# A change to a kernel

A Trainium2 kernel in raw Bass. Each change is traced through the code before it is run; then its result is given, and at the end why.

## The inputs

From the reference program:

~~~python
kernel_name = 'mk_recurrent_d1_jaxref_r8_037b91'
~~~

The reference program's inputs, by name, type and shape:

~~~text
L0_attn_hidden_states: float32 [1, 2048, 128]
L0_attn_Wq: float32 [128, 1024]
L0_attn_Wk: float32 [128, 1024]
L0_attn_Wv: float32 [128, 1024]
L0_attn_Wo: float32 [1024, 128]
L0_attn_rel_bias_emb: float32 [32, 16]
L0_ffn_Wr: float32 [128, 8]
L0_ffn_br: float32 [8]
L0_ffn_W1: float32 [8, 128, 512]
L0_ffn_b1: float32 [8, 512]
L0_ffn_W2: float32 [8, 512, 128]
L0_ffn_b2: float32 [8, 128]
~~~

## The kernel

This version passes the check below. Parts that the changes do not touch are left out, as marked.

~~~python
import concourse.bass as bass
from concourse import mybir
from contextlib import ExitStack
P = 128
S, D = 2048, 128
H, DK = 16, 64
NT = S // P
CH = 512
NC = S // CH
TC = CH // P
E, FF = 8, 512
NJ = FF // P
NPAIR = H // 2
NEAR = 3 * P
SAT = 91
BODY = 2 * NC
NUNIT = NPAIR * NC
NITER = NUNIT // BODY
RING = 8
EPS = 1e-5
F32, F32R, F16 = mybir.dt.float32, mybir.dt.float32r, mybir.dt.float16
ALU = mybir.AluOpType
ACT = mybir.ActivationFunctionType
AX = mybir.AxisListType.X
def need(eng, sem, value):
    if not isinstance(value, int) or value > 0:
        eng.wait_ge(sem, value)
def raw(ap):
    return ap.bitcast(F32)
def prepare(nc, x, emb, onehot, ident_c, wr, br, xh, xl, ident, vec, tabs, gates_d):
    with ExitStack() as ctx:
        t_ = lambda name, shape, dt=F32: ctx.enter_context(nc.sbuf_tensor(name, shape, dt))
        s_ = lambda name: ctx.enter_context(nc.semaphore(name))
        ps = [ctx.enter_context(nc.psum_tensor(f"pp{i}", [P, CH], F32)) for i in range(8)]
# ... lines 35 to 75 left out
                def link(ins):
                    done[0] += 1
                    ins.then_inc(chain, 1)
                    dve.wait_ge(chain, done[0])
# ... lines 80 to 136 left out
            def _(act):
                act.wait_ge(var_ready, 1)
                nc.scalar.activation(sd[:, :], va[:, :], ACT.Sqrt).then_inc(sd_ready, 1)
                for c in range(NC):
                    act.wait_ge(xt_ready, c + 1)
                    nc.scalar.activation(xh[:, c * CH:(c + 1) * CH], ps[c][:, :], ACT.Copy).then_inc(xh_ready, 1)
                act.wait_ge(mm_ready, 1)
                nc.scalar.activation(ex[:, :, :], ex[:, :, :], ACT.Exp).then_inc(ex_ready, 1)
# ... lines 145 to 171 left out
def experts(nc, w1, b1, w2, b2, xh, xl, gates_d, moe_d):
    with ExitStack() as ctx:
        t_ = lambda name, shape, dt=F32: ctx.enter_context(nc.sbuf_tensor(name, shape, dt))
        s_ = lambda name: ctx.enter_context(nc.semaphore(name))
        hp = [ctx.enter_context(nc.psum_tensor(f"hp{i}", [P, CH], F32)) for i in range(NJ)]
        yp = [ctx.enter_context(nc.psum_tensor(f"yp{i}", [P, CH], F32)) for i in range(2)]
# ... lines 178 to 192 left out
        def loop(eng, body):
            body(0, True, False)
            with eng.Fori(1, E // 2 - 1) as it:
                body(it, False, False)
            body(E // 2 - 1, False, True)
        with nc.Block() as block:
            @block.sync
            def _(sp):
                def body(it, first, last):
                    for b in range(2):
                        e = it * 2 + b
                        need(sp, yg_ready, (e - 1) * NC)
                        sp.dma_start(w1r[:, b, :], w1[bass.ds(e, 1), :, :].rearrange("e d h -> d (e h)")).then_inc(loaded[b], 16)
                        sp.dma_start(w2r[:, b, :, :], w2[bass.ds(e, 1), :, :].rearrange("e (j p) o -> p (e j) o", p=P)).then_inc(loaded[b], 16)
                        sp.dma_start(b1s[:, b, :], b1[bass.ds(e, 1), :].rearrange("e (j p) -> p (e j)", p=P), allow_slow_non_contiguous=True).then_inc(loaded[b], 16)
                        sp.dma_start(b2s[:, b, :], b2[bass.ds(e, 1), :].rearrange("e p -> p e"), allow_slow_non_contiguous=True).then_inc(loaded[b], 16)
                        g = bass.AP(tensor=gates_d.tensor, offset=e * S, ap=[[0, P], [1, S]])
                        sp.dma_start(gb[:, b, :], g).then_inc(gload[b], 16)
# ... lines 211 to 217 left out
            def _(pool):
                nc.gpsimd.memset(fT[:, :], 0.0).then_inc(sum_done, 1)
                def add(n, c):
                    pool.wait_ge(yg_ready, n + 1)
                    pool.wait_ge(sum_done, n + 1)
                    nc.gpsimd.tensor_tensor(fT[:, c * CH:(c + 1) * CH], fT[:, c * CH:(c + 1) * CH],
                                            yg[:, c % 2, :], ALU.add).then_inc(sum_done, 1)
                def body(it, first, last):
                    for b in range(2):
                        e = it * 2 + b
                        need(pool, yp_ready, (e - 1) * NC)
                        w2f = w2r[:, b, :, :].rearrange("p j o -> p (j o)")
                        pool.wait_ge(hi_split, e * 2 + 2)
                        nc.gpsimd.tensor_tensor(w1l[:, b, :], w1r[:, b, :], raw(w1h[:, b, :]), ALU.subtract).then_inc(split, 1)
                        nc.gpsimd.tensor_tensor(w2l[:, b, :], w2f, raw(w2h[:, b, :]), ALU.subtract).then_inc(split, 1)
                        for c in range(NC):
                            if not (first and b == 0):
                                add((e - 1) * NC + c, c)
                loop(pool, body)
# ... lines 237 to 239 left out
            def _(pe):
                def up(it, b, c):
                    e = it * 2 + b
                    n = e * NC + c
                    if c == 0:
                        pe.wait_ge(split, e * 2 + 1)
                    for j in range(NJ):
                        need(pe, h32_ready, (n - 1) * NJ + j + 1)
                        w = slice(j * P, (j + 1) * P)
                        xs = slice(c * CH, (c + 1) * CH)
                        nc.tensor.matmul(hp[j][:, :], w1h[:, b, w], xh[:, xs], start=True, stop=False)
                        nc.tensor.matmul(hp[j][:, :], w1l[:, b, w], xh[:, xs], start=False, stop=False)
                        nc.tensor.matmul(hp[j][:, :], w1h[:, b, w], xl[:, xs], start=False, stop=True).then_inc(hp_ready, 1)
                def down(it, b, c):
                    n = (it * 2 + b) * NC + c
                    if c == 0:
                        pe.wait_ge(split, (it * 2 + b) * 2 + 2)
                    need(pe, yg_ready, n - 1)
                    for j in range(NJ):
                        pe.wait_ge(h_ready, n * NJ + j + 1)
                        w = slice(j * P, (j + 1) * P)
                        nc.tensor.matmul(yp[c % 2][:, :], w2h[:, b, w], hh[:, c % 2, j, :], start=j == 0, stop=False)
                        nc.tensor.matmul(yp[c % 2][:, :], w2l[:, b, w], hh[:, c % 2, j, :], start=False, stop=False)
                        last = nc.tensor.matmul(yp[c % 2][:, :], w2h[:, b, w], hl[:, c % 2, j, :], start=False, stop=j == NJ - 1)
                    last.then_inc(yp_ready, 1)
                def body(it, first, last):
                    for b in range(2):
                        for c in range(NC):
                            up(it, b, c)
                            if c:
                                down(it, b, c - 1)
                            elif b:
                                down(it, 0, NC - 1)
                            elif not first:
                                down(it - 1, 1, NC - 1)
                loop(pe, body)
                down(E // 2 - 1, 1, NC - 1)
            @block.scalar
            def _(act):
                def split_high(it, b):
                    act.wait_ge(loaded[b], (it + 1) * 64)
                    need(act, yp_ready, (it * 2 + b - 1) * NC)
                    nc.scalar.activation(w1h[:, b, :], w1r[:, b, :], ACT.Copy).then_inc(hi_split, 1)
                    nc.scalar.activation(w2h[:, b, :], w2r[:, b, :, :].rearrange("p j o -> p (j o)"),
                                         ACT.Copy).then_inc(hi_split, 1)
                split_high(0, 0)
                def body(it, first, last):
                    for b in range(2):
                        e = it * 2 + b
                        for c in range(NC):
                            if c == 2 and not (last and b):
                                split_high(it + b, 1 - b)
                            n = e * NC + c
                            for j in range(NJ):
                                act.wait_ge(hp_ready, n * NJ + j + 1)
                                need(act, h_ready, (n - 2) * NJ + j + 1)
                                nc.scalar.activation(h32[:, c % 2, j, :], hp[j][:, :], ACT.Relu,
                                                     bias=b1s[:, b, j:j + 1]).then_inc(h32_ready, 1)
                loop(act, body)
            @block.vector
            def _(dve):
                def halves(it, b, c):
                    n = (it * 2 + b) * NC + c
                    for j in range(NJ):
                        dve.wait_ge(h32_ready, n * NJ + j + 1)
                        if j == 0:
                            need(dve, yp_ready, n - 1)
                        nc.vector.tensor_copy(hh[:, c % 2, j, :], h32[:, c % 2, j, :]).then_inc(hh_ready, 1)
                        dve.wait_ge(hh_ready, n * NJ + j + 1)
                        nc.vector.tensor_tensor(hl[:, c % 2, j, :], h32[:, c % 2, j, :],
                                                raw(hh[:, c % 2, j, :]), ALU.subtract).then_inc(h_ready, 1)
                def gated(it, b, c):
                    e = it * 2 + b
                    n = e * NC + c
                    if c == 0:
                        dve.wait_ge(gload[b], (it + 1) * 16)
                        dve.wait_ge(loaded[b], (it + 1) * 64)
                    dve.wait_ge(yp_ready, n + 1)
                    need(dve, sum_done, n)
                    nc.vector.scalar_tensor_tensor(out=yg[:, c % 2, :], in0=yp[c % 2][:, :], scalar=b2s[:, b, 0:1],
                                                   in1=gb[:, b, c * CH:(c + 1) * CH], op0=ALU.add,
                                                   op1=ALU.mult).then_inc(yg_ready, 1)
                def body(it, first, last):
                    for b in range(2):
                        for c in range(NC):
                            halves(it, b, c)
                            if c:
                                gated(it, b, c - 1)
                            elif b:
                                gated(it, 0, NC - 1)
                            elif not first:
                                gated(it - 1, 1, NC - 1)
                loop(dve, body)
                gated(E // 2 - 1, 1, NC - 1)
def near_columns(r):
    start = (r - 1) * P
    lo = max(start if r <= 1 else start + P - SAT + 1, 0)
    hi = min(start + 2 * P + SAT - 1 if r <= 1 else start + NEAR, CH)
    return slice(lo, hi), slice(lo - start, hi - start)
def chunks_of(s):
    full = 2 * TC * NC
    return list(range(min(s * full // 14, full), min((s + 1) * full // 14, full)))
def attention(nc, wq, wk, wv, wo, tabs, mask_c, xh, xl, ident, moe_d, silu_d, sT):
    with ExitStack() as ctx:
        t_ = lambda name, shape, dt=F32: ctx.enter_context(nc.sbuf_tensor(name, shape, dt))
        s_ = lambda name: ctx.enter_context(nc.semaphore(name))
        bank = lambda name: ctx.enter_context(nc.psum_tensor(name, [P, CH], F32))
        SM = [bank("SM0"), bank("SM1")]
        ST = [bank("ST0"), bank("ST1")]
        CT = [bank("CT0"), bank("CT1")]
        MV = bank("MV")
        MP = bank("MP")
        Q1 = [t_(f"Q1{h}", [P, S], F32R) for h in range(2)]
        Q2 = [t_(f"Q2{h}", [P, S], F32R) for h in range(2)]
        K1 = [[t_(f"K1{b}{h}", [P, S], F32R) for h in range(2)] for b in range(2)]
        K2 = [[t_(f"K2{b}{h}", [P, S], F32R) for h in range(2)] for b in range(2)]
        V = [t_(f"V{b}", [P, NT, 2 * DK]) for b in range(2)]
        PR = t_("PR", [P, RING, CH])
        Z = t_("Z", [P, 2, 2, CH])
        rz = t_("rz", [P, CH])
        TR = t_("TR", [P, 2, NEAR])
        TH = t_("TH", [P, 2, 2, 2, NEAR], F32R)
        TL = t_("TL", [P, 2, 2, 2, NEAR], F16)
        TM = t_("TM", [P, 2, 2, 2, NEAR], F32R)
        far = t_("far", [P, 2, 2, 2])
        fd = t_("fd", [P, 2])
        fm = t_("fm", [P, 2, 2, NT, NC])
        WR, WH, WL = t_("WR", [P, 3 * P]), t_("WH", [P, 2, 3 * P], F32R), t_("WL", [P, 2, 3 * P], F32R)
        WO = t_("WO", [P, 2, D])
        identr, ident16 = t_("identr", [P, P], F32R), t_("ident16", [P, P], F16)
        ones = t_("ones", [P, DK])
        mask = t_("mask", [P, NT, NC])
        mx, mxb, nm = t_("mx", [P, 2, TC, NC]), t_("mxb", [P, 2, TC, NC]), t_("nm", [P, 2, TC])
        w_loaded, t_loaded, c_loaded = s_("w_loaded"), s_("t_loaded"), s_("c_loaded")
        wo_loaded = [s_("wo_loaded0"), s_("wo_loaded1")]
        q_copied = [s_("q_copied0"), s_("q_copied1")]
        k_copied = [s_("k_copied0"), s_("k_copied1")]
        const_ready, wh_ready, wl_ready, tab_ready = s_("const_ready"), s_("wh_ready"), s_("wl_ready"), s_("tab_ready")
        mp_ready, hi_ready, mp_free = s_("mp_ready"), s_("hi_ready"), s_("mp_free")
        sm_ready, mx_ready, nm_ready = s_("sm_ready"), s_("mx_ready"), s_("nm_ready")
        mt_ready, rows_ready = s_("mt_ready"), s_("rows_ready")
        st_ready, exp_ready, pv_done, z_done = s_("st_ready"), s_("exp_ready"), s_("pv_done"), s_("z_done")
        zb_ready, ctx_ready, wo_ready, sum_ready = s_("zb_ready"), s_("ctx_ready"), s_("wo_ready"), s_("sum_ready")
        chain = s_("dve_chain")
        moe_loaded, moe_exp, silu_ready, silu_stored = s_("moe_loaded"), s_("moe_exp"), s_("silu_ready"), s_("silu_stored")
        job_list = {0: [("q", 13, 0)],
                    1: [("q", 5, 0), ("k", 7, 0), ("v", 9, 0), ("k", 11, 1), ("v", 13, 1)],
                    2: [("q", 5, 0), ("k", 7, 2), ("v", 9, 2), ("k", 11, 3), ("v", 13, 3)],
                    3: [("q", 13, 0)]}
        start_jobs = [("k", c) for c in range(4)] + [("v", c) for c in range(4)] + [("q", 0), ("q", 1)]
        start_banks = [ST[0], ST[1], CT[0], CT[1], MP, MV, SM[0], SM[1]]
        start_maxima = [SM[0], SM[1], CT[0], CT[1]]
        def jobs_before(l):
            full = [k for m in range(l) for k, _, _ in job_list[m % NC]]
            return len(full), sum(k != "v" for k in full)
        JOBS, HIGHS = jobs_before(BODY)
        def jobs(it, l, last):
            n, m = jobs_before(l)
            n, m = n + 10 + it * JOBS, m + 6 + it * HIGHS
            out = []
            for kind, slot, c in job_list[l % NC]:
                if last and (l >= NC and kind != "q" or l + 2 >= BODY):
                    continue
                out.append((kind, slot, c, n, m))
                n, m = n + 1, m + (kind != "v")
            return out
        def loop(eng, body):
            body(0, True, False)
            with eng.Fori(1, NITER - 1) as it:
                body(it, False, False)
            body(NITER - 1, False, True)
        with nc.Block() as block:
            @block.sync
            def _(sp):
                sp.dma_start(mask[:, :, :], mask_c).then_inc(c_loaded, 16)
                def weights(p):
                    cols = bass.ds(p * P, P)
                    for n, w in enumerate((wq, wk, wv)):
                        sp.dma_start(WR[:, n * P:(n + 1) * P], w[:, cols]).then_inc(w_loaded, 16)
                def table(p, h):
                    for a in range(2):
                        sp.dma_start(TR[:, a, :], tabs[a][bass.ds(p * 2 + h, 1), :, :].rearrange("h p n -> p (h n)")
                                     ).then_inc(t_loaded, 16)
                def load_wo(p, b):
                    sp.dma_start(WO[:, b, :], wo[bass.ds(p * P, P), :]).then_inc(wo_loaded[b], 16)
                def copy_q(u, m):
                    sp.wait_ge(hi_ready, m + 1)
                    for h in range(2):
                        cs = slice(u * CH, (u + 1) * CH)
                        sp.dma_start(raw(Q1[h][DK:P, cs]), raw(Q1[h][0:DK, cs])).then_inc(q_copied[u % 2], 16)
                def copy_k(b, c, m):
                    sp.wait_ge(hi_ready, m + 1)
                    for h in range(2):
                        cs = slice(c * CH, (c + 1) * CH)
                        sp.dma_start(raw(K2[b][h][0:DK, cs]), raw(K1[b][h][0:DK, cs])).then_inc(k_copied[b], 16)
                weights(0)
                table(0, 0)
                load_wo(0, 0)
                sp.wait_ge(tab_ready, 1)
                table(0, 1)
                for c in range(NC):
                    copy_k(0, c, c)
                for u in range(2):
                    copy_q(u, NC + u)
                def body(it, first, last):
                    for l in range(BODY):
                        b, u = l // NC, l % NC
                        p = it * 2 + b
                        more = not (last and b)
                        if u == 0 and more:
                            sp.wait_ge(wl_ready, p + 1)
                            weights(p + 1)
                            sp.wait_ge(tab_ready, p * 2 + 2)
                            table(p + 1, 0)
                        if u == 1 and more:
                            sp.wait_ge(wo_ready, it * BODY + l - 1)
                            load_wo(p + 1, 1 - b)
                        if u == 2 and more:
                            sp.wait_ge(tab_ready, p * 2 + 3)
                            table(p + 1, 1)
                        if first and l < NC:
                            need(sp, wo_ready, l)
                            sp.dma_start(rz[:, :], moe_d[:, u * CH:(u + 1) * CH]).then_inc(moe_loaded, 16)
                        for kind, _, c, _, m in jobs(it, l, last):
                            if kind == "k":
                                copy_k(1 - b, c, m)
                            elif kind == "q":
                                copy_q((u + 2) % NC, m)
                        if first and l < NC:
                            sp.wait_ge(silu_ready, l + 1)
                            sp.dma_start(silu_d[:, u * CH:(u + 1) * CH], rz[:, :]).then_inc(silu_stored, 16)
# ... lines 471 to 473 left out
            def _(pool):
# ... lines 475 to 481 left out
                def body(it, first, last):
                    for l in range(BODY):
                        g = it * BODY + l
                        z = Z[:, l % 2, :, :]
                        tile = lambda k: PR[:, 2 * k % RING:2 * k % RING + 2, :]
                        for s in range(1, NT):
                            pool.wait_ge(exp_ready, g * 2 * NT + 2 * s + 2)
                            if s == 1:
                                need(pool, zb_ready, g - 1)
                                a = tile(0)
                            else:
                                pool.wait_ge(z_done, g * (NT - 1) + s - 1)
                                a = z
# ... lines 495 to 497 left out
            def _(pe):
                def split_product(out, a, b, first=True, last=True):
                    nc.tensor.matmul(out, a[0], b[0], start=first, stop=False)
                    nc.tensor.matmul(out, a[1], b[0], start=False, stop=False)
                    return nc.tensor.matmul(out, a[0], b[1], start=False, stop=last)
                def project(kind, b, c, n, out=MP, behind=1):
                    need(pe, mp_free, n - behind + 1)
                    if kind == "v":
                        w = slice(2 * P, 3 * P)
                        for i in range(TC):
                            xs = slice((c * TC + i) * P, (c * TC + i + 1) * P)
                            last = split_product(out[:, i * P:(i + 1) * P], (xh[:, xs], xl[:, xs]),
                                                 (WH[:, b, w], WL[:, b, w]))
                    else:
                        w = slice(0, P) if kind == "q" else slice(P, 2 * P)
                        xs = slice(c * CH, (c + 1) * CH)
                        last = split_product(out[:, :], (WH[:, b, w], WL[:, b, w]), (xh[:, xs], xl[:, xs]))
                    last.then_inc(mp_ready, 1)
                def maxima(n0, b, u, m, banks=SM):
                    h, t, c = m // (TC * NC), m // NC % TC, m % NC
                    need(pe, mx_ready, n0 + m - len(banks) + 1)
                    T = u * TC + t
                    out = banks[m % len(banks)]
                    r = T - c * TC
                    near = -1 <= r <= TC
                    last = nc.tensor.matmul(out[:, :], Q1[h][:, T * P:(T + 1) * P], K1[b][h][:, c * CH:(c + 1) * CH],
                                            start=True, stop=not near)
                    if near:
                        cols, of_table = near_columns(r)
                        last = nc.tensor.matmul(out[:, cols], identr[:, :], TM[:, b, h, int(r <= 1), of_table],
                                                start=False, stop=True)
                    last.then_inc(sm_ready, 1)
                def ready_for_maxima(p, u, g, n_job):
                    pe.wait_ge(mp_free, n_job + 1)
                    pe.wait_ge(q_copied[u % 2], (p * 2 + u // 2 + 1) * 32)
                    if u == 0:
                        pe.wait_ge(tab_ready, p * 2 + 2)
                def turn(g):
                    pe.wait_ge(nm_ready, g + 1)
                    need(pe, sum_ready, g - 1)
                    for h in range(2):
                        last = nc.tensor.transpose(MV[0:TC, h * P:(h + 1) * P], nm[:, h, :], ident[:, :])
                    last.then_inc(mt_ready, 1)
                def scores(g, b, u, s, h):
# ... lines 542 to 544 left out
                    near = -1 <= r <= TC
                    nc.tensor.matmul(ST[h][:, :], K1[b][h][:, ks], Q1[h][:, qs], start=True, stop=False)
                    last = nc.tensor.matmul(ST[h][:, :], K2[b][h][0:DK + TC, ks], Q2[h][0:DK + TC, qs],
                                            start=False, stop=not near)
                    if near:
                        side, (cols, of_table) = int(r > 1), near_columns(r)
                        nc.tensor.matmul(ST[h][:, cols], identr[:, :], TH[:, b, h, side, of_table],
                                         start=False, stop=False)
                        last = nc.tensor.matmul(ST[h][:, cols], ident16[:, :], TL[:, b, h, side, of_table],
                                                start=False, stop=True)
                    last.then_inc(st_ready, 1)
                def values(g, b, par, s, after_silu=False):
                    pe.wait_ge(exp_ready, g * 2 * NT + 2 * s + 2)
                    if s == 0:
                        need(pe, ctx_ready, g - 1)
                        if after_silu:
                            pe.wait_ge(silu_ready, g)
                    for h in range(2):
                        rows = slice(h * DK, (h + 1) * DK)
                        last = nc.tensor.matmul(CT[par][rows, :], V[b][:, s, rows], PR[:, (2 * s + h) % RING, :],
                                                start=s == 0, stop=s == NT - 1)
                    last.then_inc(pv_done, 1)
                def sums(g, par):
                    pe.wait_ge(z_done, (g + 1) * (NT - 1))
                    pe.wait_ge(rows_ready, g + 1)
                    for h in range(2):
                        last = nc.tensor.matmul(MV[h * DK:(h + 1) * DK, :], ones[:, :], Z[:, par, h, :],
                                                start=True, stop=True)
                    last.then_inc(zb_ready, 1)
                def output(g, b, it):
                    pe.wait_ge(ctx_ready, g + 1)
                    pe.wait_ge(wo_loaded[b], (it + 1) * 16)
                    nc.tensor.matmul(MV[:, :], WO[:, b, :], rz[:, :], start=True, stop=True).then_inc(wo_ready, 1)
                pe.wait_ge(wl_ready, 1)
                for n, (kind, c) in enumerate(start_jobs):
                    project(kind, 0, c, n, start_banks[n % 8], 8)
                ready_for_maxima(0, 0, 0, 9)
                for m in range(2 * TC * NC):
                    maxima(0, 0, 0, m, start_maxima)
                turn(0)
                def body(it, first, last):
                    for l in range(BODY):
                        b, u = l // NC, l % NC
                        g, p = it * BODY + l, it * 2 + b
                        nb, nu = (l + 1) % BODY // NC, (l + 1) % NC
                        lb, lit = ((l - 1) % BODY) // NC, it if l else it - 1
                        final = last and l == BODY - 1
                        todo = {slot: (kind, c, n) for kind, slot, c, n, _ in jobs(it, l, last)}
                        pe.wait_ge(rows_ready, g + 1)
                        if u == 0:
                            pe.wait_ge(k_copied[b], (it + 1) * 32 * NC)
                        if not final:
                            q_job = [n for kind, _, _, n, _ in jobs(it, l - 1, last) if kind == "q"][0] if l else 9 + it * JOBS
                            ready_for_maxima(it * 2 + (l + 1) // NC, nu, g + 1, q_job)
                        for s in range(NT):
                            chunks = [] if final else chunks_of(s)
                            for h in range(2):
                                scores(g, b, u, s, h)
                                for m in chunks[h:h + 1]:
                                    maxima((g + 1) * 2 * TC * NC, nb, nu, m)
                            if s:
                                values(g, b, l % 2, s - 1, first and 1 <= l <= NC)
                            elif not (first and l == 0):
                                values(g - 1, lb, (l - 1) % 2, NT - 1)
                            for m in chunks[2:]:
                                maxima((g + 1) * 2 * TC * NC, nb, nu, m)
                            if s == 14 and not final:
                                turn(g + 1)
                            if not (first and l == 0):
                                if s == 2:
                                    sums(g - 1, (l - 1) % 2)
                                if s == 8:
                                    output(g - 1, lb, lit)
                            if s in todo:
                                kind, c, n = todo[s]
                                if kind == "q":
                                    project("q", (l + 2) % BODY // NC, (u + 2) % NC, n)
                                else:
                                    project(kind, 1 - b, c, n)
                loop(pe, body)
                values(NUNIT - 1, 1, 1, NT - 1)
                pe.wait_ge(sum_ready, NUNIT - 1)
                sums(NUNIT - 1, 1)
                output(NUNIT - 1, 1, NITER - 1)
            @block.scalar
            def _(act):
                def split_weights(p, b):
                    act.wait_ge(w_loaded, (p + 1) * 48)
                    nc.scalar.activation(WH[:, b, :], WR[:, :], ACT.Copy).then_inc(wh_ready, 1)
                def high(kind, b, c, n, src=MP):
                    act.wait_ge(mp_ready, n + 1)
                    for h in range(2):
                        dst = Q1[h] if kind == "q" else K1[b][h]
                        last = nc.scalar.activation(dst[0:DK, c * CH:(c + 1) * CH], src[h * DK:(h + 1) * DK, :], ACT.Copy)
                    last.then_inc(hi_ready, 1)
                split_weights(0, 0)
                for n, (kind, c) in enumerate(start_jobs):
                    if kind != "v":
                        high(kind, 0, c, n, start_banks[n % 8])
                def body(it, first, last):
                    for l in range(BODY):
                        b, u = l // NC, l % NC
                        g, p = it * BODY + l, it * 2 + b
                        todo = {slot: (kind, c, n) for kind, slot, c, n, _ in jobs(it, l, last)}
                        if u == 0:
                            act.wait_ge(tab_ready, p * 2 + 2)
                        for s in range(NT):
                            for h in range(2):
                                n = g * 2 * NT + 2 * s + h
                                act.wait_ge(st_ready, n + 1)
                                if s >= 4 or not (first and l == 0):
                                    act.wait_ge(pv_done, g * NT + s - 3)
                                    if s >= 4:
                                        k = g * (NT - 1) + max(s - 5, 0) + 1
                                    else:
                                        k = (g - 1) * (NT - 1) + NT + s - 4
                                    act.wait_ge(z_done, k)
                                side = int(s - u * TC > 1)
                                nc.scalar.activation(PR[:, (2 * s + h) % RING, :], ST[h][:, :], ACT.Exp,
                                                     bias=far[:, b, h, side:side + 1]).then_inc(exp_ready, 1)
                            if s in todo and todo[s][0] != "v":
                                kind, c, n = todo[s]
                                high(kind, 1 - b, (u + 2) % NC if kind == "q" else c, n)
                            if s == 9 and u == 0 and not (last and b):
                                split_weights(p + 1, 1 - b)
                            if s == 10 and first and l < NC:
                                act.wait_ge(moe_loaded, (l + 1) * 16)
                                need(act, ctx_ready, l)
                                nc.scalar.activation(CT[1 - l % 2][:, :], rz[:, :], ACT.Exp, scale=-1.0).then_inc(moe_exp, 1)
                loop(act, body)
            @block.vector
            def _(dve):
                links = [0, None]
                def link(ins):
                    links[0] += 1
                    ins.then_inc(chain, 1)
                    dve.wait_ge(chain, links[0] if links[1] is None else links[1] + links[0])
                def split_weights(p, b):
                    dve.wait_ge(wh_ready, p + 1)
                    nc.vector.tensor_tensor(WL[:, b, :], WR[:, :], raw(WH[:, b, :]), ALU.subtract).then_inc(wl_ready, 1)
                def table_far(p, b, h):
                    dve.wait_ge(t_loaded, (p * 2 + h + 1) * 32)
                    nc.vector.tensor_copy(far[:, b, h, 0:1], TR[:, 0, NEAR - 1:NEAR])
                    link(nc.vector.tensor_copy(far[:, b, h, 1:2], TR[:, 0, 0:1]))
                    link(nc.vector.tensor_tensor(fd[:, h:h + 1], far[:, b, h, 1:2], far[:, b, h, 0:1], ALU.subtract))
                    dve.wait_ge(c_loaded, 16)
                    nc.vector.tensor_scalar(fm[:, b, h, :, :], mask[:, :, :], fd[:, h:h + 1], far[:, b, h, 0:1],
                                            ALU.mult, ALU.add)
                def table_side(b, h, side):
                    f = far[:, b, h, side:side + 1]
                    nc.vector.tensor_scalar(TM[:, b, h, side, :], TR[:, 1, :], f, None, ALU.subtract)
                    link(nc.vector.tensor_scalar(TH[:, b, h, side, :], TR[:, 0, :], f, None, ALU.subtract))
                    last = nc.vector.scalar_tensor_tensor(out=TL[:, b, h, side, :], in0=TR[:, 0, :], scalar=f,
                                                          in1=raw(TH[:, b, h, side, :]), op0=ALU.subtract,
                                                          op1=ALU.subtract)
                    if side:
                        last.then_inc(tab_ready, 1)
                def low(kind, b, c, n, m, part, src=MP):
                    if part == 0:
                        dve.wait_ge(mp_ready, n + 1)
                    if kind == "v":
                        if part == 0:
                            nc.vector.tensor_copy(V[b][:, c * TC:(c + 1) * TC, :],
                                                  src[:, :].rearrange("p (t d) -> p t d", t=TC)).then_inc(mp_free, 1)
                        return
                    if part == 0:
                        dve.wait_ge(hi_ready, m + 1)
                    cs = slice(c * CH, (c + 1) * CH)
                    dst, hi = ((Q2[part][0:DK, cs], Q1[part]) if kind == "q" else
                               (K1[b][part][DK:P, cs], K1[b][part]))
                    ins = nc.vector.tensor_tensor(dst, src[part * DK:(part + 1) * DK, :], raw(hi[0:DK, cs]), ALU.subtract)
                    if part:
                        ins.then_inc(mp_free, 1)
                def reduce(n0, m, banks=SM):
                    h, t, c = m // (TC * NC), m // NC % TC, m % NC
                    dve.wait_ge(sm_ready, n0 + m + 1)
                    nc.vector.reduce_max(mx[:, h, t, c:c + 1], banks[m % len(banks)][:, :], AX).then_inc(mx_ready, 1)
                def combine(g, b, u):
                    dve.wait_ge(mx_ready, (g + 1) * 2 * TC * NC)
                    link(nc.vector.tensor_tensor(mxb[:, :, :, :], mx[:, :, :, :], fm[:, b, :, u * TC:(u + 1) * TC, :], ALU.add))
                    nc.vector.tensor_reduce(nm[:, :, :], mxb[:, :, :, :], AX, ALU.max, negate=True).then_inc(nm_ready, 1)
                def rows(g, u):
                    dve.wait_ge(mt_ready, g + 1)
                    for h in range(2):
                        src = MV[0:TC, h * P:(h + 1) * P].unsqueeze(1).to_broadcast([TC, TC, P])
                        dst = Q2[h][DK:DK + TC, u * CH:(u + 1) * CH].rearrange("p (t q) -> p t q", t=TC)
                        own = ident[0:TC, 0:TC].unsqueeze(2).to_broadcast([TC, TC, P])
                        last = nc.vector.tensor_tensor(dst, src, own, ALU.mult)
                    last.then_inc(rows_ready, 1)
                def invert(g, i, after_silu=False):
                    if i == 0:
                        dve.wait_ge(zb_ready, g + 1)
                        need(dve, wo_ready, g)
                        if after_silu:
                            dve.wait_ge(silu_stored, (g + 1) * 16)
                    cs = slice(i * DK, (i + 1) * DK)
                    return nc.vector.reciprocal(rz[:, cs], MV[:, cs])
                def silu(l, i):
                    e = CT[1 - l % 2]
                    if i == 0:
                        dve.wait_ge(moe_exp, l + 1)
                        link(nc.vector.tensor_scalar(e[:, :], e[:, :], 1.0, None, ALU.add))
                    elif i < 5:
                        cs = slice((i - 1) * P, i * P)
                        ins = nc.vector.reciprocal(e[:, cs], e[:, cs])
                        if i == 4:
                            link(ins)
                    else:
                        nc.vector.tensor_tensor(rz[:, :], e[:, :], rz[:, :], ALU.mult).then_inc(silu_ready, 1)
                def normalise(g, par):
                    dve.wait_ge(pv_done, (g + 1) * NT)
                    nc.vector.tensor_tensor(rz[:, :], CT[par][:, :], rz[:, :], ALU.mult).then_inc(ctx_ready, 1)
                def accumulate(g, u):
                    dve.wait_ge(wo_ready, g + 1)
                    cs = slice(u * CH, (u + 1) * CH)
                    need(dve, sum_ready, g - NC + 1)
                    nc.vector.tensor_tensor(sT[:, cs], MV[:, :], sT[:, cs], ALU.add).then_inc(sum_ready, 1)
                nc.vector.tensor_copy(identr[:, :], ident[:, :])
                nc.vector.tensor_copy(ident16[:, :], ident[:, :])
                split_weights(0, 0)
                m = 0
                for n, (kind, c) in enumerate(start_jobs):
                    for part in range(2):
                        low(kind, 0, c, n, m, part, start_banks[n % 8])
                    m += kind != "v"
                    if n in (1, 5):
                        table_far(0, 0, n // 4)
                        for side in range(2):
                            table_side(0, n // 4, side)
                for m in range(2 * TC * NC):
                    reduce(0, m, start_maxima)
                dve.wait_ge(const_ready, 6)
                combine(0, 0, 0)
                rows(0, 0)
                start_links = links[0] + 2 * NC
                body_links = 2 * 2 * 4 + BODY * 2
                invert_at = [(3, 0), (3, 1), (3, 2), (4, 1), (4, 2), (5, 0), (5, 1), (5, 2)]
                silu_at = [(11, 1), (12, 0), (12, 2), (13, 0), (13, 1), (15, 0)]
                def body(it, first, last):
                    links[:] = [0, start_links - (2 * NC if first else 0) + it * body_links]
                    for l in range(BODY):
                        b, u = l // NC, l % NC
                        g, p = it * BODY + l, it * 2 + b
                        nb, nu = (l + 1) % BODY // NC, (l + 1) % NC
                        final, opening = last and l == BODY - 1, first and l == 0
                        todo = {slot: (kind, c, n, m) for kind, slot, c, n, m in jobs(it, l, last)}
                        with_silu = first and l < NC
                        for s in range(NT):
                            chunks = [] if final else chunks_of(s)
                            for k in range(3):
                                for m in chunks[k:k + 1]:
                                    reduce((g + 1) * 2 * TC * NC, m)
                                if not opening:
                                    if (s, k) in invert_at:
                                        ins = invert(g - 1, invert_at.index((s, k)), first and l <= NC)
                                    if (s, k) == (6, 0):
                                        link(ins)
                                        normalise(g - 1, (l - 1) % 2)
                                    if (s, k) == (9, 1):
                                        accumulate(g - 1, (u - 1) % NC)
                                elif (s, k) == (6, 0):
                                    links[0] += 1
                                    dve.sem_inc(chain, 1)
                                if s - 1 in todo and k:
                                    kind, c, n, m = todo[s - 1]
                                    low(kind, 1 - b, (u + 2) % NC if kind == "q" else c, n, m, k - 1)
                                if not (last and b):
                                    if u == 0 and (s, k) == (10, 2):
                                        split_weights(p + 1, 1 - b)
                                    if u in (1, 2) and (s, k) == (7, 1):
                                        table_far(p + 1, 1 - b, u - 1)
                                    if u in (1, 2) and (s, k) in ((9, 2), (11, 1)):
                                        table_side(1 - b, u - 1, (s - 9) // 2)
                                if (s, k) == (13, 2) and not final:
                                    combine(g + 1, nb, nu)
                                if (s, k) == (14, 2) and not final:
                                    rows(g + 1, nu)
                                if with_silu and (s, k) in silu_at:
                                    silu(l, silu_at.index((s, k)))
                    assert last or links[0] + (0 if first else 2 * NC) == body_links + 2 * NC, (links, body_links)
                loop(dve, body)
                for i in range(8):
                    ins = invert(NUNIT - 1, i)
                link(ins)
                normalise(NUNIT - 1, 1)
                accumulate(NUNIT - 1, NC - 1)
def finish(nc, x, silu_d, ident, sT, out):
    with ExitStack() as ctx:
        t_ = lambda name, shape, dt=F32: ctx.enter_context(nc.sbuf_tensor(name, shape, dt))
        s_ = lambda name: ctx.enter_context(nc.semaphore(name))
        ps = [ctx.enter_context(nc.psum_tensor(f"op{i}", [P, CH], F32)) for i in range(NC)]
        xt, gt, pt = t_("xt2", [P, NT, D]), t_("gt", [P, S]), t_("pt", [P, S])
        x_in, g_in = [s_(f"o_x{c}") for c in range(NC)], [s_(f"o_g{c}") for c in range(NC)]
        prod_ready, t_ready, o_ready, stored = s_("o_prod"), s_("o_t"), s_("o_sum"), s_("o_stored")
        xv = x.rearrange("o (t p) d -> p (o t) d", p=P)
        ov = out.rearrange("o (t p) d -> p (o t) d", p=P)
        with nc.Block() as block:
            @block.sync
            def _(sp):
                for c in range(NC):
                    sp.dma_start(gt[:, c * CH:(c + 1) * CH], silu_d[:, c * CH:(c + 1) * CH]).then_inc(g_in[c], 16)
                    sp.dma_start(xt[:, c * TC:(c + 1) * TC, :], xv[:, c * TC:(c + 1) * TC, :]).then_inc(x_in[c], 16)
                for c in range(NC):
                    sp.wait_ge(o_ready, c + 1)
                    sp.dma_start(ov[:, c * TC:(c + 1) * TC, :], xt[:, c * TC:(c + 1) * TC, :]).then_inc(stored, 16)
                sp.wait_ge(stored, 16 * NC)
            @block.vector
            def _(dve):
                for c in range(NC):
                    cs = slice(c * CH, (c + 1) * CH)
                    dve.wait_ge(g_in[c], 16)
                    nc.vector.tensor_tensor(pt[:, cs], sT[:, cs], gt[:, cs], ALU.mult).then_inc(prod_ready, 1)
                for c in range(NC):
                    dve.wait_ge(x_in[c], 16)
                    dve.wait_ge(t_ready, c + 1)
                    ts = slice(c * TC, (c + 1) * TC)
                    nc.vector.tensor_tensor(xt[:, ts, :], ps[c][:, :].rearrange("p (t d) -> p t d", t=TC), xt[:, ts, :],
                                            ALU.add).then_inc(o_ready, 1)
            @block.tensor
            def _(pe):
                for c in range(NC):
                    pe.wait_ge(prod_ready, c + 1)
                    for i in range(TC):
                        at = slice((c * TC + i) * P, (c * TC + i + 1) * P)
                        last = nc.tensor.transpose(ps[c][:, i * P:(i + 1) * P], pt[:, at], ident[:, :])
                    last.then_inc(t_ready, 1)
def build(nc, x, wq, wk, wv, wo, emb, wr, br, w1, b1, w2, b2, onehot, ident_c, mask_c, out):
    vec = nc.dram_tensor("bias_by_distance", [2, H, CH], F32, kind="Internal").ap()
    tabs = [nc.dram_tensor(f"bias_window{a}", [H, P, NEAR], F32, kind="Internal").ap() for a in range(2)]
    gates_d = nc.dram_tensor("gates", [E, S], F32, kind="Internal").ap()
    moe_d = nc.dram_tensor("moe", [D, S], F32, kind="Internal").ap()
    silu_d = nc.dram_tensor("silu", [D, S], F32, kind="Internal").ap()
    with ExitStack() as ctx:
        ident = ctx.enter_context(nc.sbuf_tensor("ident", [P, P], F32))
        sT = ctx.enter_context(nc.sbuf_tensor("sT", [P, S], F32))
        with nc.sbuf_tensor("xh", [P, S], F32R) as xh, nc.sbuf_tensor("xl", [P, S], F32R) as xl:
# ... lines 881 to 884 left out
_INS = ["L0_attn_hidden_states", "L0_attn_Wq", "L0_attn_Wk", "L0_attn_Wv", "L0_attn_Wo", "L0_attn_rel_bias_emb",
        "L0_ffn_Wr", "L0_ffn_br", "L0_ffn_W1", "L0_ffn_b1", "L0_ffn_W2", "L0_ffn_b2"]
def constants():
# ... lines 888 to 896 left out
    for t in range(16):
        for c in range(4):
            mask[:, t, c] = float(t - 4 * c <= 1)
    return {"onehot": onehot, "ident": ident, "mask": mask}
def kernel(**inputs):
    import numpy as _np
    import concourse.bacc as _bacc
    from concourse import mybir as _mybir
    from concourse.bass_utils import run_bass_kernel_spmd as _run
    nc = _bacc.Bacc("TRN2", target_bir_lowering=False, num_devices=1)
    arrays, args = {}, []
    given = {n: inputs[n] for n in _INS}
    given.update(constants())
    for name, a in given.items():
        a = _np.ascontiguousarray(a)
        arrays[f"in_{name}"] = a
        args.append(nc.dram_tensor(f"in_{name}", a.shape, _mybir.dt.from_np(a.dtype), kind="ExternalInput").ap())
    args.append(nc.dram_tensor("out_0", (1, 2048, 128), _mybir.dt.float32, kind="ExternalOutput").ap())
    build(nc, *args)
    r = _run(nc, [arrays], core_ids=[0])
    return r.results[0]["out_0"]
~~~

## The check

Each version is built for the chip and then run in the instruction-level simulator with its race detector on. The run must end, and the outputs must be finite and agree with the reference within bounds. A version can fail by a data race, a semaphore race, a deadlock, NaN or inf, wrong values, a read of memory that it has not written, or a refusal by the build. The simulator fills memory that was never written with NaN and refuses most reads of bytes that still belong to an earlier tile.

## Change 1, to the kernel above

~~~diff
--- before.py
+++ after.py
@@ -382,24 +382,22 @@
         zb_ready, ctx_ready, wo_ready, sum_ready = s_("zb_ready"), s_("ctx_ready"), s_("wo_ready"), s_("sum_ready")
         chain = s_("dve_chain")
         moe_loaded, moe_exp, silu_ready, silu_stored = s_("moe_loaded"), s_("moe_exp"), s_("silu_ready"), s_("silu_stored")
-        job_list = {0: [("q", 13, 0)],
-                    1: [("q", 5, 0), ("k", 7, 0), ("v", 9, 0), ("k", 11, 1), ("v", 13, 1)],
-                    2: [("q", 5, 0), ("k", 7, 2), ("v", 9, 2), ("k", 11, 3), ("v", 13, 3)],
-                    3: [("q", 13, 0)]}
+        job_list = {u: [("q", 5, 0), ("kkvv"[u], 10, 2 * (u % 2)), ("kkvv"[u], 15, 2 * (u % 2) + 1)] for u in range(NC)}
         start_jobs = [("k", c) for c in range(4)] + [("v", c) for c in range(4)] + [("q", 0), ("q", 1)]
         start_banks = [ST[0], ST[1], CT[0], CT[1], MP, MV, SM[0], SM[1]]
         start_maxima = [SM[0], SM[1], CT[0], CT[1]]
-        def jobs_before(l):
-            full = [k for m in range(l) for k, _, _ in job_list[m % NC]]
-            return len(full), sum(k != "v" for k in full)
+        def jobs_of(l, last):
+            return [(kind, slot, c) for kind, slot, c in job_list[l % NC]
+                    if not (last and (l >= NC and kind != "q" or l + 2 >= BODY))]
+        def jobs_before(l, last=False):
+            full = [kind for m in range(l) for kind, _, _ in jobs_of(m, last)]
+            return len(full), sum(kind != "v" for kind in full)
         JOBS, HIGHS = jobs_before(BODY)
         def jobs(it, l, last):
-            n, m = jobs_before(l)
+            n, m = jobs_before(l, last)
             n, m = n + 10 + it * JOBS, m + 6 + it * HIGHS
             out = []
-            for kind, slot, c in job_list[l % NC]:
-                if last and (l >= NC and kind != "q" or l + 2 >= BODY):
-                    continue
+            for kind, slot, c in jobs_of(l, last):
                 out.append((kind, slot, c, n, m))
                 n, m = n + 1, m + (kind != "v")
             return out
@@ -594,7 +592,7 @@
                         if u == 0:
                             pe.wait_ge(k_copied[b], (it + 1) * 32 * NC)
                         if not final:
-                            q_job = [n for kind, _, _, n, _ in jobs(it, l - 1, last) if kind == "q"][0] if l else 9 + it * JOBS
+                            q_job = jobs(it, l - 1, last)[0][3] if l else it * JOBS + 10 - len(job_list[NC - 1])
                             ready_for_maxima(it * 2 + (l + 1) // NC, nu, g + 1, q_job)
                         for s in range(NT):
                             chunks = [] if final else chunks_of(s)
@@ -665,7 +663,7 @@
                             if s in todo and todo[s][0] != "v":
                                 kind, c, n = todo[s]
                                 high(kind, 1 - b, (u + 2) % NC if kind == "q" else c, n)
-                            if s == 9 and u == 0 and not (last and b):
+                            if s == 3 and u == 0 and not (last and b):
                                 split_weights(p + 1, 1 - b)
                             if s == 10 and first and l < NC:
                                 act.wait_ge(moe_loaded, (l + 1) * 16)
@@ -788,6 +786,8 @@
                         nb, nu = (l + 1) % BODY // NC, (l + 1) % NC
                         final, opening = last and l == BODY - 1, first and l == 0
                         todo = {slot: (kind, c, n, m) for kind, slot, c, n, m in jobs(it, l, last)}
+                        before = [] if opening else jobs(it, l - 1, last) if l else jobs(it - 1, BODY - 1, False)
+                        late = [(kind, c, n, m) for kind, slot, c, n, m in before if slot == NT - 1]
                         with_silu = first and l < NC
                         for s in range(NT):
                             chunks = [] if final else chunks_of(s)
@@ -808,13 +808,16 @@
                                 if s - 1 in todo and k:
                                     kind, c, n, m = todo[s - 1]
                                     low(kind, 1 - b, (u + 2) % NC if kind == "q" else c, n, m, k - 1)
+                                if s == 0 and k and late:
+                                    kind, c, n, m = late[0]
+                                    low(kind, 1 - (b if u else 1 - b), c, n, m, k - 1)
                                 if not (last and b):
-                                    if u == 0 and (s, k) == (10, 2):
+                                    if u == 0 and (s, k) == (4, 0):
                                         split_weights(p + 1, 1 - b)
                                     if u in (1, 2) and (s, k) == (7, 1):
                                         table_far(p + 1, 1 - b, u - 1)
-                                    if u in (1, 2) and (s, k) in ((9, 2), (11, 1)):
-                                        table_side(1 - b, u - 1, (s - 9) // 2)
+                                    if u in (1, 2) and (s, k) in ((9, 2), (12, 1)):
+                                        table_side(1 - b, u - 1, (s - 9) // 3)
                                 if (s, k) == (13, 2) and not final:
                                     combine(g + 1, nb, nu)
                                 if (s, k) == (14, 2) and not final:
~~~

### Trace

**Step 1. The diff, hunk by hunk.**
- `job_list`: every unit now runs a q job at slot 5 and two k or v jobs at slots 10 and 15. k falls in u=0,1 and v in u=2,3. This touches MP, Q1/Q2, K1/K2, V, `mp_ready`, `mp_free`, `hi_ready`, `q_copied` and `k_copied`.
- `jobs_of` / `jobs_before(l, last)`: numbering now counts only jobs kept in the last body.
- `q_job`: takes the first job of the preceding unit, or a formula at l=0.
- ACT `split_weights`: slot 9 becomes slot 3 (WR, WH, `w_loaded`, `wh_ready`).
- DVE `late`: a slot-15 job gets its `low` at s=0 of the next unit.
- DVE `split_weights` moves from (10,2) to (4,0). The second `table_side` moves from (11,1) to (12,1).

**Step 2. Job numbers.** Each group of four units gives 3·4=12 jobs with 3+3+1+1=8 highs, so JOBS=24 and HIGHS=16. The old list had 1+5+5+1=12 and 8, so the totals agree. First body: l=0 has n=10,11,12 and m=6,7,8; l=7 has n=31,32,33. The trip it=1 starts at 34 = 10+24.

Last body: l=0..3 keep all 12 jobs; l=4 and l=5 keep q alone, at offsets 12 and 13; l=6,7 keep none. Does the filter leave a gap? The old count would have put l=5's q after two dropped jobs, but `jobs_before(l, last)` counts through `jobs_of`, so n stays consecutive. PE, ACT, DVE and SP all use the same list in slot order q, k, k, so `hi_ready` also follows m.

**Step 3. `q_job`.** At l≥1, `jobs(it, l - 1, last)[0][3]` is the q of unit l-1, which writes the chunk for unit l+1. Can the list be empty? In the last body only l-1=6 gives an empty list, and l=7 is `final`, so it is skipped.

At l=0 the value is it·24+7. For it=1 that is 31, the q of the first body's unit 7. For it=0 it is 7, a wait of `mp_free` ≥ 8, while start job q1 is n=9. Too weak? The prologue's `ready_for_maxima(0, 0, 0, 9)` already held PE to `mp_free` ≥ 10, so chunk 1's `low` is covered, and `q_copied[1]` ≥ 32 covers its DMA.

**Step 4. The late job.** At l=0 of a middle trip, `jobs(it - 1, BODY - 1, False)` gives v with n=(it-1)·24+33, or 33 for it=1. The preceding body was never the last one, so that job was issued. For last and l=5, `before` holds only the slot-5 q, so `late` is empty.

Target buffer: at u=0 the expression `1 - (b if u else 1 - b)` is b, the pair just begun, which matches `project(kind, 1 - b, ...)` under the earlier b. At u>0 it is 1-b, also matching. A late job is never q, so c needs no shift.

**Step 5. Does anyone read V or K before the late write?** V[b] tiles 12–15 are written at s=0 of the new pair and read by `values` with s≥12, issued at PE s=13. Between them PE issues q at slot 5 behind `need(pe, mp_free, n - behind + 1)`, which equals n, so every older job must be freed. In the last body l=4 still has its q, so that wait exists there.

Late k c=1 in u=0 and c=3 in u=1 are finished at s=0 of u=1 and u=2. Maxima of the next pair start at u=3, where `q_job` is unit 2's q, later than both.

**Step 6. Is a buffer overwritten while the previous pair needs it?** k now begins at u=0 slot 10 into K1/K2[1-b]. The previous pair's last scores were issued in its u=3. ACT waits on `mp_ready` from a later PE matmul, and matmuls complete in program order. DVE and the DMA follow `mp_ready` or `hi_ready`.

V[1-b] has its last read at u=0, s=0, and is rewritten only from u=2. Q chunk u+2 was last read by unit g-2; unit g reads u and the maxima read u+1. No overlap appears.

**Step 7. Weights moved earlier, and the first use moved too.** WH/WL[1-b] are now first read by k at u=0, s=10; `project` in the loop has no `wl_ready` wait. Which edge orders the WL write before PE? DVE writes WL at (4,0), then issues `low` of q at (6,1) and (6,2), whose last part increments `mp_free`. PE's slot-10 project waits for exactly that q. The Trainium skill's VectorE page says the next op does not start until the pipe empties unless it is not held, and calls that no visibility fence. So this edge rests on the strict FIFO queue. The intervening operations include the inversions and several that are themselves semaphore-waited: the reductions and `link(ins)` at (6,0), which waits on the chain after the WL op. WH is ordered earlier by `wh_ready`.

The old WH[1-b] was last read by q at u=1 of the preceding pair. Later `mp_ready` waits on ACT and DVE cover that.

**Step 8. Can the early split hang?** ACT at u=0, s=3 waits `w_loaded` ≥ (p+2)·48. SP issues those loads at the start of u=0 after `wl_ready` ≥ p+1, reached a pair earlier. At it=0, l=4, SP first needs `silu_ready` ≥ 4, produced by DVE at (15,0) of l=3. That needs nothing from l=4.

DVE at (4,0) reduces m=9 first. PE gives that after scores of s=4, h=0, with `mx_ready` needed only through m=7. Then DVE waits `wh_ready`, which ACT gives after exp s=3. The lines opening `scores` are left out, but this edge points backward in slots.

WR is not reloaded until the next pair's `wl_ready` wait.

**Step 9. Slot-15 waits.** PE at s=15 needs the slot-10 job freed, by DVE at s=11. ACT `high` at s=15 needs that project. DVE `low` at next s=0 needs both. SP's `copy_k` for slot 15 precedes its `silu_ready` wait and the store; DVE needs `silu_stored` only at (3,0) of the next unit. At ACT s=10, `high` precedes the moe exp, whose load came earlier on SP. The edges all run forward, with no cycle.

**Step 10. DMA counts.** `q_copied` of one parity is waited on in unit l+1 before unit l+2 issues its next copy of that parity. `k_copied[b]` receives 4·32=128 per pair, as the wait expects. No two outstanding sets share a target.

**Step 11. Tables and chain.** `(s - 9) // 3` gives 0 at 9 and 1 at 12. Links remain 4 per table half and 2 per unit, so the assertion's count is unchanged. `tab_ready` still rises within u=1 and u=2, before the u=3 use. Operand shapes and memories are unchanged, and MP is rewritten only after `mp_free`.

**Step 12. Weighing.** No fault was found. The riskiest access is PE's slot-10 read of WL in u=0, closed by `need(pe, mp_free, n - behind + 1)` behind the q `low` that DVE issues after the split. The late V write is closed by the same line at slot 5. The forecast is a pass.

Verdict before the run: it passes the check (chance of passing: 90 in 100).

### Result

The version passed the check.

## Why change 1 passed

A near version deadlocked:

~~~text
DeadlockException: Deadlock detected!
simulate(): machine quiescent with 43 timeline(s) still parked — deadlock:
  core 0 I-11875: parked on SemWait { wait: SyncWait { sync_type: semaphore, id: 151, ant_name: Some("mp_free"), wait_mode: sem_ge_imm, wait_value: Some(97), wait_reg: None }, receive_overhead_ns: 29 }
  core 0 I-1650
~~~

From that version to this one:

~~~diff
--- before.py
+++ after.py
@@ -387,15 +387,16 @@
         start_banks = [ST[0], ST[1], CT[0], CT[1], MP, MV, SM[0], SM[1]]
         start_maxima = [SM[0], SM[1], CT[0], CT[1]]
-        def jobs_before(l):
-            full = [k for m in range(l) for k, _, _ in job_list[m % NC]]
-            return len(full), sum(k != "v" for k in full)
+        def jobs_of(l, last):
+            return [(kind, slot, c) for kind, slot, c in job_list[l % NC]
+                    if not (last and (l >= NC and kind != "q" or l + 2 >= BODY))]
+        def jobs_before(l, last=False):
+            full = [kind for m in range(l) for kind, _, _ in jobs_of(m, last)]
+            return len(full), sum(kind != "v" for kind in full)
         JOBS, HIGHS = jobs_before(BODY)
         def jobs(it, l, last):
-            n, m = jobs_before(l)
+            n, m = jobs_before(l, last)
             n, m = n + 10 + it * JOBS, m + 6 + it * HIGHS
             out = []
-            for kind, slot, c in job_list[l % NC]:
-                if last and (l >= NC and kind != "q" or l + 2 >= BODY):
-                    continue
+            for kind, slot, c in jobs_of(l, last):
                 out.append((kind, slot, c, n, m))
                 n, m = n + 1, m + (kind != "v")
@@ -592,5 +593,5 @@
                             pe.wait_ge(k_copied[b], (it + 1) * 32 * NC)
                         if not final:
-                            q_job = [n for kind, _, _, n, _ in jobs(it, l - 1, last) if kind == "q"][0] if l else 10 - 3 + it * JOBS
+                            q_job = jobs(it, l - 1, last)[0][3] if l else it * JOBS + 10 - len(job_list[NC - 1])
                             ready_for_maxima(it * 2 + (l + 1) // NC, nu, g + 1, q_job)
                         for s in range(NT):
~~~

The easiest place to break is the job numbering in the last body, because `project` waits `need(pe, mp_free, n - behind + 1)`, which is `mp_free` ≥ n. That wait is met only if every smaller number is really issued and freed.

With NITER = 4 and JOBS = 24, the last body starts at 82. Units l=0..3 take 82 to 93, and l=4 keeps only its q, 94. Its two k jobs are dropped. `jobs_before(l, last)` counts through `jobs_of`, so l=5's q is 95. It waits for 95, which jobs 0 to 94 supply.

The near version's `jobs_before(l)` counted the dropped jobs too: 15 before l=5, so n = 97. The wait for 97 could never be met after 95 increments. The message shows `mp_free` with `wait_value: Some(97)`; the parked instruction is likely PE's slot-5 q projection, since the message names no engine. Its `q_job` line gave the same formula in numbers, so the numbering alone explains the deadlock.

The earlier passing kernel also counted dropped jobs, but its `job_list` put only a q in unit 0 and the q first in unit 1. Nothing was dropped before the last kept job, and 94 and 95 stayed consecutive. The deciding rule comes from the code; the message confirms it.

The trace in hindsight. The forecast was right. Step 2 decided it: it asked whether the filter leaves a gap and closed that with `jobs_before(l, last)`; its offsets 12 and 13 give 94 and 95. One detail of step 7 does not hold in the opening unit: there no inversion runs, and (6,0) only does `dve.sem_inc(chain, 1)` with no wait, so of the operations it names only the reductions stand between the WL write and the q `low`. The order by the queue that the step rests on is not changed by this. Step 12 ranked the WL read as riskiest, while the near version shows the numbering was the place that broke. Step 8 left open the unprinted opening of `scores`; the run settles that no deadlock arises there in the simulator. Step 7's reliance on queue order is accepted by the simulator, which settles nothing about the chip.

To carry over. When a job schedule is reordered and a last trip drops some jobs, recount the numbers of the jobs that remain: a semaphore threshold taken from a job number must count only jobs that are issued, unless the increments of the dropped jobs are supplied in another way, as `dve.sem_inc(chain, 1)` does for a link in the opening unit.
